# A change to a kernel

A Trainium2 kernel in Tile for eight cores. Each change is traced through the code before it is run; then its result is given, and at the end why.

## The inputs

From the reference program:

~~~python
kernel_name = 'mk_conv_preact_d1_conv_nchw8_9882b9'
_drawn_inputs = setup_float32
def setup_float32(seed: int = 0):
    np.random.seed(seed)
    _w = jnp.asarray
    def _rec_inputs():
        import jax
        import jax.numpy as jnp
        _gk = jax.random.key(0)
        x = -0.000125 + 0.9999 * jax.random.normal(jax.random.fold_in(_gk, 1), (32, 8, 256, 512), jnp.float32)
        return x
    x = _rec_inputs()
    def _L0_conv_setup():
        import jax, jax.numpy as jnp
        import numpy as np
        T, B, N, D = (32, 8, 256, 512)
        TAU = 2.0
        VTH = 1.0
        ALPHA = 4.0
        def _spike(v):
            s = jax.nn.sigmoid(ALPHA * v)
            return s + jax.lax.stop_gradient((v > 0).astype(v.dtype) - s)
        key = jax.random.key(0)
        k0, k1, k2 = jax.random.split(key, 3)
        scale = 1.0 / np.sqrt(D)
        return {'x': jax.random.normal(k0, (T, B, N, D), jnp.float32), 'tr_mx': jnp.zeros((B, N, D), jnp.float32), 'W_lif': jax.random.normal(k1, (D, D), jnp.float32) * scale, 'b_lif': jnp.zeros((D,), jnp.float32), 'W_rec': jax.random.normal(k2, (D, D), jnp.float32) * scale, 'b_rec': jnp.zeros((D,), jnp.float32)}
    _L0_conv_all = _L0_conv_setup()
    _L0_conv_in = {k: v for k, v in _L0_conv_all.items() if k in ('tr_mx', 'W_lif', 'b_lif', 'W_rec', 'b_rec', )}
    del _L0_conv_all
    return {
        "x": x,
        "L0_conv_tr_mx": _L0_conv_in["tr_mx"],
        "L0_conv_W_lif": _L0_conv_in["W_lif"],
        "L0_conv_b_lif": _L0_conv_in["b_lif"],
        "L0_conv_W_rec": _L0_conv_in["W_rec"],
        "L0_conv_b_rec": _L0_conv_in["b_rec"],
    }
def setup_float32(seed=0):
    import zlib
    import numpy as np
    out = dict(_drawn_inputs(seed))
    spreads = {'L0_conv_tr_mx': (0.0, 0.587), 'L0_conv_b_lif': (0.0, 0.1), 'L0_conv_b_rec': (0.0, 0.1)}
    factors = {}
    for name, (base, spread) in spreads.items():
        noise = np.random.default_rng([zlib.crc32(name.encode()), seed]).standard_normal(out[name].shape)
        drawn = base * np.exp(spread * noise) if base else spread * noise
        out[name] = jnp.asarray(drawn.astype(out[name].dtype))
    for name, factor in factors.items():
        out[name] = (out[name] * factor).astype(out[name].dtype)
    return out
def setup_inputs():
    return {k: jnp.asarray(v).astype(jnp.bfloat16) for k, v in setup_float32(0).items()}
~~~

## The kernel

This version passes the check below.

~~~python
import ml_dtypes
import numpy as np
from concourse import bass, mybir
from concourse.libnrt import (
    PhysicalAddress,
    get_dma_mask_from_physical,
    logical_to_physical_core_id,
)
A = mybir.AluOpType
AF = mybir.ActivationFunctionType
ET = mybir.EngineType
BF = mybir.dt.bfloat16
F32 = mybir.dt.float32
T, B, N, D = 32, 8, 256, 512
NARM = 256
RING = 5
EARLY = 12
CHUNK = 4
BATCHES = [1, 1, 1, 1] + [2] * 14
LOCAL = 3
LEAD = 5
XT = 19
def input_shard_spec():
    return {
        "x": (None, ("core_a", "core_b"), None, None),
        "L0_conv_tr_mx": (("core_a", "core_b", "hbm"), None, None),
    }
def _consts():
    c = np.zeros((128, 40), np.float32)
    c[:, 0:32] = 2.0 ** np.arange(32)[None, :]
    c[:, 32] = 1.0
    c[65, 33] = -1.0
    return c
def _constb():
    c = np.zeros((128, 384), np.float32)
    c[:, 0:128] = np.eye(128)
    c[:, [128 + 64, 128 + 65, 128 + 96]] = -1.0
    c[:, [256 + 0, 256 + 32]] = 1.0
    return c.astype(ml_dtypes.bfloat16)
def _sel():
    s = np.zeros((8, 8, 128), np.float32)
    for r in range(8):
        s[r, 2 * (r // 2) : 2 * (r // 2) + 2, :] = 1.0 / (2 * N * D)
    return s.reshape(64, 128)
def kernel(tc, ins, outs):
    nc = tc.nc
    x, out = ins["x"], outs[0]
    consts = nc.inline_tensor(_consts(), name="gn_consts")
    constb = nc.inline_tensor(_constb(), name="gn_constb")
    seld = nc.inline_tensor(_sel(), name="gn_sel")
    pid = nc.sync.partition_id()
    own = pid % 2
    batch_of, starts = {}, []
    t0 = 0
    for j, n in enumerate(BATCHES):
        starts.append(t0)
        for t in range(t0, t0 + n):
            batch_of[t] = j
        t0 += n
    with (
        tc.tile_pool(name="const", bufs=1) as cp,
        tc.tile_pool(name="work", bufs=2) as wp,
        tc.tile_pool(name="pst", bufs=1, space=bass.MemoryType.PSUM) as pst,
        tc.tile_pool(name="ps1", bufs=2, space=bass.MemoryType.PSUM) as ps1,
        tc.tile_pool(name="ps2", bufs=2, space=bass.MemoryType.PSUM) as ps2,
        tc.tile_pool(name="pss", bufs=1, space=bass.MemoryType.PSUM) as pss,
    ):
        ring = [cp.tile([128, 8, 2 * D], BF, name=f"ring{i}") for i in range(RING)]
        recvs = {j: cp.tile([8, 2 * n], F32, name=f"recv{j}") for j, n in enumerate(BATCHES) if starts[j] >= LOCAL}
        xs, xo = {}, {}
        cst = cp.tile([128, 40], F32, name="cst")
        onesn = cp.tile([128, 128], F32, name="onesn")
        half = cp.tile([128, 32], F32, name="half")
        cbf = cp.tile([128, 384], BF, name="cbf")
        sel = cp.tile([8, 128], F32, name="sel")
        wl = cp.tile([128, 4, D], BF, name="wl")
        wr = cp.tile([128, 4, D], BF, name="wr")
        bl = cp.tile([1, D], BF, name="bl")
        br = cp.tile([128, 2, D], BF, name="br")
        lst = cp.tile([128, D], BF, name="lst")
        warm = cp.tile([128, 512], BF, name="warm")
        ident = cbf[:, 0:128]
        mem = cp.tile([128, 2 * D], BF, name="mem", tag="xx", bufs=XT)
        for t in range(T):
            if t < EARLY:
                xs[t] = cp.tile([128, 2 * D], BF, name=f"x{t}", tag="xx", bufs=XT)
            else:
                xs[t] = cp.tile([128, 2 * D], BF, name=f"x{t}")
        chunks = [list(range(t, min(T, t + CHUNK))) for t in range(EARLY, T, CHUNK)]
        def load_x(t):
            src = x[t, bass.ds(own, 1)].rearrange("o (p q) d -> p (o q d)", q=2)
            nc.sync.dma_start(out=xs[t][:], in_=src)
        def load_other(t):
            src = x[t, bass.ds(1 - own, 1)].rearrange("o (p q) d -> p (o q d)", q=2)
            xo[t] = wp.tile([128, 2 * D], BF, name=f"xo{t}", tag="xo", bufs=4)
            nc.sync.dma_start(out=xo[t][:], in_=src)
        with (
            tc.collective(
                replica_groups=[list(range(8))],
                shared_outs=[r[:] for r in ring] + [r[:] for r in recvs.values()] + [xs[t][:] for t in range(EARLY, T)],
                sems=len(recvs) + 2 * RING + 2 + len(chunks),
            ) as cc,
            tc.manual_schedule(),
        ):
            sems = list(cc.sems)
            st_sems = {j: sems.pop() for j in recvs}
            arr_sems = [sems.pop() for _ in range(RING)]
            credits = [sems.pop() for _ in range(RING)]
            fed = [sems.pop() for _ in chunks]
            told = sems.pop()
            arr_half = sems.pop()
            parts = {}
            negm, rstd, rs2, R = {}, {}, {}, {}
            def part(j, o=""):
                if (j, o) not in parts:
                    parts[j, o] = cp.tile([128, 2 * BATCHES[j]], F32, name=f"part{o}{j}")
                return parts[j, o]
            def add_up(t, src, o="", on_dve=False):
                j = batch_of[t]
                i = t - starts[j]
                p = part(j, o)[:, i : i + 1]
                if on_dve:
                    jd = wp.tile([128, 2 * D], BF, name="jd", bufs=1)
                    nc.vector.tensor_scalar(jd[:], src[:], 1.0, 0.0, op0=A.mult, op1=A.add, accum_out=p)
                else:
                    ja = wp.tile([128, 2 * D], BF, name="ja", bufs=1)
                    nc.scalar.activation(ja[:], src[:], AF.Identity, accum_out=p)
            def square_up(t, src, o=""):
                j = batch_of[t]
                n, i = BATCHES[j], t - starts[j]
                ja = wp.tile([128, 2 * D], BF, name="ja", bufs=1)
                nc.scalar.activation(ja[:], src[:], AF.Square, accum_out=part(j, o)[:, n + i : n + i + 1])
            def stats_send(j):
                n = BATCHES[j]
                loc = pss.tile([1, 2 * n], F32, name="loc", tag="st")
                nc.tensor.matmul(loc[:], cst[:, 32:33], part(j)[:], start=True, stop=True)
                mine = cp.tile([1, 2 * n], F32, name=f"mine{j}")
                nc.scalar.copy(mine[:], loc[:])
                inc = cc.remote_dma_broadcast_einops(
                    recvs[j][:], mine[:], remote_sem=st_sems[j], repeat="R p f -> S (R p) f"
                )
                cc.wait_inc(st_sems[j], inc, acquire=[recvs[j][:]])
            def stats_finish(j):
                n, s0 = BATCHES[j], starts[j]
                tot = pss.tile([128, 2 * n], F32, name="tot", tag="st")
                if s0 < LOCAL:
                    nc.tensor.matmul(tot[:], onesn[:], part(j)[:], start=True, stop=False)
                    nc.tensor.matmul(tot[:], onesn[:], part(j, "o")[:], start=False, stop=True)
                else:
                    nc.tensor.matmul(tot[:], sel[:], recvs[j][:], start=True, stop=True)
                ms = cp.tile([128, 2 * n], F32, name=f"ms{j}")
                m, e2 = ms[:, 0:n], ms[:, n : 2 * n]
                nm = cp.tile([128, n], F32, name=f"nm{j}")
                ve = cp.tile([128, n], F32, name=f"ve{j}")
                rd = cp.tile([128, n], F32, name=f"rd{j}")
                r2 = cp.tile([128, n], F32, name=f"r2{j}")
                sd = cp.tile([128, n], F32, name=f"sd{j}")
                rr = cp.tile([128, n], BF, name=f"rr{j}")
                for i in range(n):
                    t = s0 + i
                    negm[t] = nm[:, i : i + 1]
                    rstd[t] = rd[:, i : i + 1]
                    rs2[t] = r2[:, i : i + 1]
                    R[t] = rr[:, i : i + 1]
                nc.vector.tensor_copy(ms[:], tot[:])
                yield
                nc.vector.scalar_tensor_tensor(ve[:], m, -1.0, m, op0=A.mult, op1=A.mult)
                nc.vector.tensor_scalar(nm[:], m, -1.0, None, op0=A.mult)
                yield
                nc.vector.tensor_tensor(ve[:], ve[:], e2, op=A.add)
                nc.vector.tensor_copy(rr[64:128, :], ms[64:128, 0:n])
                yield
                nc.vector.tensor_scalar(ve[:], ve[:], 0.0, 1e-5, op0=A.max, op1=A.add)
                nc.vector.tensor_tensor(rr[96:128, :], ms[96:128, 0:n], rr[96:128, :], op=A.subtract)
                if n == 1:
                    nc.gpsimd.tensor_tensor(rd[:], ve[:], half[:, 0:n], op=A.pow)
                    yield
                    nc.vector.tensor_tensor(rr[0:64, :], ve[0:64, :], rd[0:64, :], op=A.mult)
                    nc.vector.tensor_tensor(sd[:], ve[:], rd[:], op=A.mult)
                    nc.vector.tensor_tensor(r2[:], rd[:], cst[:, s0 : s0 + n], op=A.mult)
                else:
                    nc.scalar.activation(sd[:], ve[:], AF.Sqrt)
                    yield
                    nc.vector.tensor_copy(rr[0:64, :], sd[0:64, :])
                    nc.vector.reciprocal(rd[:], sd[:])
                    yield
                    nc.vector.tensor_tensor(r2[:], rd[:], cst[:, s0 : s0 + n], op=A.mult)
                nc.vector.tensor_tensor(rr[32:64, :], sd[32:64, :], rr[32:64, :], op=A.subtract)
            pending = []
            def small(k=1):
                for _ in range(k):
                    while pending:
                        try:
                            next(pending[0])
                            break
                        except StopIteration:
                            pending.pop(0)
            xT, xm, p1, g = {}, {}, {}, {}
            state = {}
            def transposed(src):
                pt = pst.tile([128, 4, 256], BF, name="pt")
                for k in range(4):
                    for q in range(2):
                        nc.tensor.transpose(
                            pt[:, k, q * 128 : (q + 1) * 128], src[:, q * D + k * 128 : q * D + (k + 1) * 128], ident
                        )
                return pt
            def first(t):
                pt = transposed(xs[t])
                xT[t] = cp.tile([128, 4, 256], BF, name=f"xT{t}", tag="xx", bufs=XT)
                i = t - starts[batch_of[t]]
                total = part(batch_of[t])[:, i : i + 1]
                if t == 0:
                    nc.vector.tensor_scalar(xT[t][:], pt[:], 1.0, 0.0, op0=A.mult, op1=A.add, accum_out=total)
                else:
                    nc.scalar.activation(xT[t][:], pt[:], AF.Identity, accum_out=total)
            def center(t):
                xm[t] = wp.tile([128, 4, 256], BF, name="xm")
                nc.scalar.activation(xm[t][:], xT[t][:], AF.Identity, bias=negm[t])
            def shifted(t):
                nc.gpsimd.tensor_tensor(xs[t][:], xs[t][:], br[:].rearrange("p q d -> p (q d)"), op=A.add)
            def product_raw(t, part=range(4)):
                if t not in p1:
                    p1[t] = ps1.tile([128, 4, 256], F32, name="p1")
                for e in part:
                    for k in range(4):
                        nc.tensor.matmul(
                            p1[t][:, e, :],
                            wl[:, k, e * 128 : (e + 1) * 128],
                            xT[t][:, k, :],
                            start=(k == 0 and e % 2 == 0),
                            stop=False,
                        )
            def product_bias(t):
                for e in range(4):
                    nc.tensor.matmul(
                        p1[t][:, e, :],
                        lst[:, e * 128 : (e + 1) * 128],
                        R[t].broadcast_to([128, 256]),
                        start=False,
                        stop=(e % 2 == 1),
                    )
            def charge(t):
                Y = wp.tile([128, 4, 256], F32, name="Y", bufs=1)
                nc.vector.scalar_tensor_tensor(Y[:], p1[t][:], rs2[t], state["u"][:], op0=A.mult, op1=A.add)
                state["Y"] = Y
            def gate(t):
                g[t] = wp.tile([128, 4, 256], BF, name="g")
                nc.vector.scalar_tensor_tensor(
                    g[t][:], state["Y"][:], float(2.0 ** (t + 1)), xm[t][:], op0=A.is_le, op1=A.mult
                )
            def reset(t):
                u = wp.tile([128, 4, 256], F32, name="u", bufs=1)
                nc.vector.scalar_tensor_tensor(
                    u[:], state["Y"][:], float(2.0 ** (t + 1)), state["Y"][:], op0=A.is_le, op1=A.mult
                )
                state["u"] = u
            p2s = {}
            def second(t, halves=range(2)):
                for q in halves:
                    p2 = ps2.tile([128, D], F32, name="p2")
                    for k in range(4):
                        nc.tensor.matmul(
                            p2[:], g[t][:, k, q * 128 : (q + 1) * 128], wr[:, k, :], start=(k == 0), stop=(k == 3)
                        )
                    p2s[t, q] = p2
            def final(t, q):
                nc.vector.scalar_tensor_tensor(
                    ring[t % RING][:, 0, q * D : (q + 1) * D],
                    p2s.pop((t, q))[:],
                    rstd[t],
                    xs[t][:, q * D : (q + 1) * D],
                    op0=A.mult,
                    op1=A.add,
                )
            def phys(lg, r, par):
                return PhysicalAddress.from_phys(logical_to_physical_core_id(lg - lg % 8 + r, par, trn_type="TRN2"))
            def engines_for(me, peers):
                masks = {i: get_dma_mask_from_physical(me.phys, peers[i].phys) for i in range(1, 8)}
                engs = {}
                for i in sorted(masks, key=lambda i: bin(masks[i]).count("1")):
                    engs[i] = next(e for e in range(16) if masks[i] >> e & 1 and e not in engs.values())
                return engs
            feeds = {2 * c + 2: c for c in range(len(chunks))}
            def ship(t, half=None):
                s, nxt = t % RING, (t + 1) % RING
                slot = ring[s][:] if half is None else ring[s][:, :, half * D : (half + 1) * D]
                arrived = arr_half if half == 0 else arr_sems[s]
                for arm in tc.SwitchCoreId([ET.Pool], n=NARM):
                    lg, par = arm.logical, arm.node_id_4 & 1
                    r = lg % 8
                    peers = [phys(lg, i, par) for i in range(8)]
                    c = feeds.get(t)
                    if c is not None and r == 1:
                        mask = get_dma_mask_from_physical(arm.pa.phys, peers[0].phys)
                        for i in chunks[c]:
                            cc.remote_dma(
                                xs[i][:],
                                xo[i][:],
                                remote_sem=fed[c],
                                pid=peers[0].pnc,
                                routing_id=peers[0].rid,
                                dma_engine_mask=mask,
                            )
                    if c is not None and r == 0:
                        mask = get_dma_mask_from_physical(peers[1].phys, arm.pa.phys)
                        cc.wait_inc(
                            fed[c], len(chunks[c]) * bin(mask).count("1"), acquire=[xs[i][:] for i in chunks[c]]
                        )
                    if r != 0:
                        mask = get_dma_mask_from_physical(arm.pa.phys, peers[0].phys)
                        if t >= RING:
                            cc.wait_inc(credits[s], 1, block_collective=True)
                        cc.remote_dma(
                            slot[:, r, :],
                            slot[:, 0, :],
                            remote_sem=arrived,
                            pid=peers[0].pnc,
                            routing_id=peers[0].rid,
                            dma_engine_mask=mask,
                        )
                    else:
                        if half == 0:
                            cc.wait_entry_barrier(synchronizes=[ring[s][:]])
                        if RING <= t + 1 < T:
                            engs = engines_for(arm.pa, peers)
                            cc.remote_sem_update(
                                credits[nxt],
                                pid=peers[1].pnc,
                                routing_id=peers[1].rid,
                                dma_engine_mask=1 << engs[1],
                                release=[ring[nxt][:]],
                                local_sem=told,
                            )
                            cc.remote_dma_fused(
                                [
                                    bass.RemoteDMATransfer(
                                        dma_engine_mask=1 << engs[i],
                                        srcs=[],
                                        dsts=[
                                            bass.Dst(None, rid=peers[i].rid, pnc=peers[i].pnc, write_sem=credits[nxt].sem)
                                        ],
                                        alu_op=bass.HOSTGEN_ALU_COPY,
                                    )
                                    for i in range(2, 8)
                                ],
                                local_sem=told,
                            )
                        if t == T - 1:
                            cc.wait_inc(told, 7 * (T - RING), block_collective=True)
                        tot = sum(bin(get_dma_mask_from_physical(p.phys, peers[0].phys)).count("1") for p in peers[1:])
                        cc.wait_inc(arrived, tot, acquire=[slot])
            def store(t, half=None):
                dst = out[t].rearrange("b (p q) d -> p b (q d)", q=2)
                src = ring[t % RING][:]
                if half is not None:
                    dst, src = (v[:, :, half * D : (half + 1) * D] for v in (dst, src))
                with tc.If(pid == 0):
                    nc.sync.dma_start(out=dst, in_=src)
            nc.vector.memset(warm[:], 0.0)
            nc.vector.memset(onesn[:], 1.0 / (2 * N * D))
            nc.vector.memset(half[:], -0.5)
            wact = cp.tile([128, 8], F32, name="wact")
            nc.vector.memset(wact[:], 0.0)
            nc.scalar.dma_start(out=cbf[:], in_=constb[:, :])
            nc.scalar.dma_start(out=wl[:], in_=ins["L0_conv_W_lif"][:, :].rearrange("(k p) e -> p k e", p=128))
            nc.scalar.dma_start(out=bl[:], in_=ins["L0_conv_b_lif"][:].rearrange("(o d) -> o d", o=1))
            nc.scalar.activation(wact[:], wact[:], AF.Sqrt)
            load_x(0)
            load_other(0)
            nc.gpsimd.dma_start(out=cst[:], in_=consts[:, :])
            nc.sync.dma_start(out=mem[:], in_=ins["L0_conv_tr_mx"][0].rearrange("(p q) d -> p (q d)", q=2))
            load_x(1)
            load_other(1)
            load_x(2)
            load_other(2)
            nc.sync.dma_start(out=wr[:], in_=ins["L0_conv_W_rec"][:, :].rearrange("(k p) e -> p k e", p=128))
            nc.sync.dma_start(
                out=br[:],
                in_=ins["L0_conv_b_rec"][:].rearrange("(o q d) -> o q d", o=1, q=1).broadcast_to([128, 2, D]),
            )
            nc.sync.dma_start(out=sel[:], in_=seld[bass.ds(pid * 8, 8), :])
            for t in range(3, EARLY):
                load_x(t)
            wps = ps2.tile([128, D], F32, name="p2")
            for i in range(9):
                nc.tensor.matmul(wps[:], warm[:, 0:128], warm[:], start=True, stop=True)
            first(0)
            square_up(0, xs[0])
            add_up(0, xo[0], "o", True)
            square_up(0, xo[0], "o")
            rows = ps2.tile([128, D], F32, name="p2")
            for k in range(4):
                nc.tensor.matmul(rows[:], cbf[:, 128:256], wl[:, k, :], start=(k == 0), stop=False)
            nc.tensor.matmul(rows[:], cbf[0:1, 256:384], bl[:], start=False, stop=True)
            rowh = wp.tile([128, D], BF, name="rowh", tag="jd", bufs=1)
            nc.scalar.copy(rowh[:], rows[:])
            square_up(1, xs[1])
            product_raw(0, range(2))
            fin = stats_finish(0)
            nc.vector.scalar_tensor_tensor(lst[:], rowh[:], cst[:, 33:34], rows[:], op0=A.mult, op1=A.add)
            for _ in range(4):
                next(fin)
            memt = transposed(mem)
            u0 = wp.tile([128, 4, 256], F32, name="u", bufs=1)
            nc.scalar.activation(u0[:], memt[:], AF.Copy)
            state["u"] = u0
            product_raw(0, range(2, 4))
            add_up(1, xo[1], "o", True)
            for _ in fin:
                pass
            center(0)
            shifted(0)
            first(1)
            product_bias(0)
            square_up(1, xo[1], "o")
            square_up(2, xs[2])
            add_up(2, xo[2], "o", True)
            square_up(2, xo[2], "o")
            def paced(t):
                if t % 2 == 0 or t // 2 >= len(chunks):
                    return
                c = chunks[t // 2]
                nc.sync.keepalive_nop([nc.sync.lower_ap(xm[t][:])])
                with tc.If(pid != 0):
                    for i in c:
                        load_x(i)
                for i in c:
                    xo[i] = wp.tile([128, 2 * D], BF, name=f"xo{i}", tag="xo", bufs=4)
                with tc.If(pid == 1):
                    for i in c:
                        nc.sync.dma_start(out=xo[i][:], in_=x[i, 0].rearrange("(p q) d -> p (q d)", q=2))
            def ship_out(t, half=None):
                ship(t, half)
                store(t, half)
            def finish(t):
                pending.append(stats_finish(batch_of[t]))
                small()
            def take(t):
                if t < T:
                    first(t)
                    if t >= LOCAL:
                        square_up(t, xs[t])
            half_a, half_b = range(2), range(2, 4)
            charge(0)
            product_raw(1, half_a)
            gate(0)
            finish(1)
            product_raw(1, half_b)
            small()
            reset(0)
            small(2)
            center(1)
            second(0)
            final(0, 0)
            ship_out(0, 0)
            small()
            final(0, 1)
            small(9)
            take(2)
            product_bias(1)
            ship_out(0, 1)
            shifted(1)
            paced(1)
            charge(1)
            product_raw(2, half_a)
            take(3)
            gate(1)
            finish(2)
            product_raw(2, half_b)
            small()
            reset(1)
            small(2)
            second(1, [0])
            stats_send(3)
            second(1, [1])
            center(2)
            final(1, 0)
            small()
            final(1, 1)
            small(9)
            take(4)
            product_bias(2)
            ship_out(1)
            shifted(2)
            charge(2)
            product_raw(3, half_a)
            take(5)
            product_raw(3, half_b)
            gate(2)
            reset(2)
            second(2, [0])
            final(2, 0)
            finish(3)
            small()
            second(2, [1])
            small(2)
            center(3)
            final(2, 1)
            small(9)
            stats_send(batch_of[4])
            take(6)
            product_bias(3)
            ship_out(2)
            shifted(3)
            paced(3)
            charge(3)
            product_raw(4, half_a)
            take(7)
            product_raw(4, half_b)
            gate(3)
            reset(3)
            second(3, [0])
            final(3, 0)
            finish(4)
            small()
            second(3, [1])
            small(2)
            center(4)
            final(3, 1)
            small(9)
            stats_send(batch_of[6])
            take(8)
            product_bias(4)
            ship_out(3)
            shifted(4)
            for t in range(4, T):
                paced(t)
                fresh = t + 2 < T and starts[batch_of[t + 2]] == t + 2
                if fresh and t > 4:
                    pending.append(stats_finish(batch_of[t + 2]))
                charge(t)
                small()
                if t > 4:
                    final(t - 1, 1)
                    small()
                    ship_out(t - 1)
                if t + 1 < T:
                    product_raw(t + 1)
                    product_bias(t + 1)
                    center(t + 1)
                    shifted(t + 1)
                take(t + LEAD)
                if fresh and t == 4:
                    pending.append(stats_finish(batch_of[t + 2]))
                gate(t)
                small()
                second(t)
                reset(t)
                small()
                final(t, 0)
                small(9)
                i = t + LEAD
                if i < T and (i == T - 1 or batch_of[i + 1] != batch_of[i]):
                    stats_send(batch_of[i])
            final(T - 1, 1)
            ship_out(T - 1)
~~~

## The check

Each version is built for the chip and then run in the instruction-level simulator with its race detector on. The run must end, and the outputs must be finite and agree with the reference within bounds. A version can fail by a data race, a semaphore race, a deadlock, NaN or inf, wrong values, a read of memory that it has not written, or a refusal by the build. The simulator fills memory that was never written with NaN and refuses most reads of bytes that still belong to an earlier tile. Tile gives a tile its slot at its first write; tiles of one tag take their slots in the order in which the code first writes them, while other ready work may be reordered; a deadlock over slots is found when the kernel is built. The race detector takes semaphore waits and drains, with what follows from them, as order. Queue order serves between TensorE's matmuls and transposes, except in the row-tile case below; on another engine it does not order a compute instruction's write after an earlier compute instruction's read, whatever the distance. It also counts as data races, when nothing orders them, two engines on one PSUM bank and 32-partition quadrant, reads included; two matmuls from different row tiles of one tiling mode into one bank and quadrant; and two Pool instructions in which different Q7 cores both read or both write the same 16 partitions, the cores being counted from each operand's start partition. A wait on an engine's compute instruction covers its earlier compute instructions. Most reads of SBUF or PSUM bytes last written under another tensor's name are refused, padding included.

## Change 1, to the kernel above

~~~diff
--- before.py
+++ after.py
@@ -15,11 +15,11 @@
 NARM = 256
 RING = 5
 EARLY = 12
-CHUNK = 4
-BATCHES = [1, 1, 1, 1] + [2] * 14
-LOCAL = 3
-LEAD = 5
-XT = 19
+CHUNK = 2
+BATCHES = [1, 1] + [2] * 15
+LOCAL = 8
+LEAD = 7
+XT = 20
 def input_shard_spec():
     return {
         "x": (None, ("core_a", "core_b"), None, None),
@@ -78,7 +78,7 @@
         bl = cp.tile([1, D], BF, name="bl")
         br = cp.tile([128, 2, D], BF, name="br")
         lst = cp.tile([128, D], BF, name="lst")
-        warm = cp.tile([128, 512], BF, name="warm")
+        warm = wp.tile([128, 512], BF, name="warm", tag="ja", bufs=1)
         ident = cbf[:, 0:128]
         mem = cp.tile([128, 2 * D], BF, name="mem", tag="xx", bufs=XT)
         for t in range(T):
@@ -172,7 +172,7 @@
                 yield
                 nc.vector.tensor_scalar(ve[:], ve[:], 0.0, 1e-5, op0=A.max, op1=A.add)
                 nc.vector.tensor_tensor(rr[96:128, :], ms[96:128, 0:n], rr[96:128, :], op=A.subtract)
-                if n == 1:
+                if s0 < LOCAL:
                     nc.gpsimd.tensor_tensor(rd[:], ve[:], half[:, 0:n], op=A.pow)
                     yield
                     nc.vector.tensor_tensor(rr[0:64, :], ve[0:64, :], rd[0:64, :], op=A.mult)
@@ -281,7 +281,7 @@
                 for i in sorted(masks, key=lambda i: bin(masks[i]).count("1")):
                     engs[i] = next(e for e in range(16) if masks[i] >> e & 1 and e not in engs.values())
                 return engs
-            feeds = {2 * c + 2: c for c in range(len(chunks))}
+            feeds = {c + 4: c for c in range(len(chunks))}
             def ship(t, half=None):
                 s, nxt = t % RING, (t + 1) % RING
                 slot = ring[s][:] if half is None else ring[s][:, :, half * D : (half + 1) * D]
@@ -350,13 +350,20 @@
                             cc.wait_inc(told, 7 * (T - RING), block_collective=True)
                         tot = sum(bin(get_dma_mask_from_physical(p.phys, peers[0].phys)).count("1") for p in peers[1:])
                         cc.wait_inc(arrived, tot, acquire=[slot])
+            pieces = []
             def store(t, half=None):
+                slot = ring[t % RING][:]
                 dst = out[t].rearrange("b (p q) d -> p b (q d)", q=2)
-                src = ring[t % RING][:]
-                if half is not None:
-                    dst, src = (v[:, :, half * D : (half + 1) * D] for v in (dst, src))
                 with tc.If(pid == 0):
-                    nc.sync.dma_start(out=dst, in_=src)
+                    for i in range(2 if half is None else 1):
+                        if half is None:
+                            part = (slice(None), slice(4 * i, 4 * i + 4), slice(None))
+                        else:
+                            part = (slice(None), slice(None), slice(half * D, half * D + D))
+                        if len(pieces) >= 2:
+                            nc.sync.keepalive_nop([nc.sync.lower_ap(pieces[-2])])
+                        nc.sync.dma_start(out=dst[part], in_=slot[part])
+                        pieces.append(dst[part])
             nc.vector.memset(warm[:], 0.0)
             nc.vector.memset(onesn[:], 1.0 / (2 * N * D))
             nc.vector.memset(half[:], -0.5)
@@ -380,7 +387,9 @@
                 in_=ins["L0_conv_b_rec"][:].rearrange("(o q d) -> o q d", o=1, q=1).broadcast_to([128, 2, D]),
             )
             nc.sync.dma_start(out=sel[:], in_=seld[bass.ds(pid * 8, 8), :])
-            for t in range(3, EARLY):
+            load_x(3)
+            load_other(3)
+            for t in range(4, EARLY):
                 load_x(t)
             wps = ps2.tile([128, D], F32, name="p2")
             for i in range(9):
@@ -417,10 +426,13 @@
             square_up(2, xs[2])
             add_up(2, xo[2], "o", True)
             square_up(2, xo[2], "o")
+            add_up(3, xo[3], "o", True)
+            for t in range(4, 7):
+                load_other(t)
             def paced(t):
-                if t % 2 == 0 or t // 2 >= len(chunks):
+                if t < 3 or t - 3 >= len(chunks):
                     return
-                c = chunks[t // 2]
+                c = chunks[t - 3]
                 nc.sync.keepalive_nop([nc.sync.lower_ap(xm[t][:])])
                 with tc.If(pid != 0):
                     for i in c:
@@ -436,11 +448,19 @@
             def finish(t):
                 pending.append(stats_finish(batch_of[t]))
                 small()
-            def take(t):
-                if t < T:
-                    first(t)
-                    if t >= LOCAL:
+            def square_own(*ts):
+                for t in ts:
+                    if t < T:
                         square_up(t, xs[t])
+            def square_other(t):
+                square_up(t, xo[t], "o")
+            def take(*ts):
+                for t in ts:
+                    if t < T:
+                        first(t)
+            def tell(t):
+                if t < T and t >= LOCAL and (t == T - 1 or batch_of[t + 1] != batch_of[t]):
+                    stats_send(batch_of[t])
             half_a, half_b = range(2), range(2, 4)
             charge(0)
             product_raw(1, half_a)
@@ -451,107 +471,184 @@
             reset(0)
             small(2)
             center(1)
-            second(0)
+            second(0, [0])
+            take(2)
+            second(0, [1])
+            square_own(3)
+            square_other(3)
+            load_other(7)
             final(0, 0)
             ship_out(0, 0)
             small()
             final(0, 1)
             small(9)
-            take(2)
             product_bias(1)
             ship_out(0, 1)
             shifted(1)
-            paced(1)
             charge(1)
             product_raw(2, half_a)
             take(3)
             gate(1)
+            shifted(2)
             finish(2)
             product_raw(2, half_b)
             small()
             reset(1)
             small(2)
+            center(2)
             second(1, [0])
-            stats_send(3)
+            square_own(4)
+            take(4)
+            square_other(4)
             second(1, [1])
-            center(2)
             final(1, 0)
-            small()
+            add_up(4, xo[4], "o", True)
+            small(9)
+            product_bias(2)
             final(1, 1)
+            ship_out(1)
+            charge(2)
+            product_raw(3)
+            product_bias(3)
+            shifted(3)
+            square_own(5)
+            take(5)
+            gate(2)
+            small()
+            reset(2)
+            square_other(5)
+            center(3)
+            second(2)
+            final(2, 0)
+            add_up(5, xo[5], "o", True)
+            shifted(4)
+            charge(3)
+            final(2, 1)
+            ship_out(2)
+            paced(3)
+            product_raw(4, half_a)
+            finish(4)
+            take(6)
+            square_own(6)
+            gate(3)
+            small()
+            product_raw(4, half_b)
+            reset(3)
+            center(4)
+            small(2)
+            second(3)
+            square_other(6)
+            small()
+            final(3, 0)
             small(9)
-            take(4)
-            product_bias(2)
-            ship_out(1)
-            shifted(2)
-            charge(2)
-            product_raw(3, half_a)
-            take(5)
-            product_raw(3, half_b)
-            gate(2)
-            reset(2)
-            second(2, [0])
-            final(2, 0)
-            finish(3)
-            small()
-            second(2, [1])
+            product_bias(4)
+            shifted(5)
+            add_up(6, xo[6], "o", True)
+            square_own(7)
+            take(7)
+            charge(4)
+            final(3, 1)
+            ship_out(3)
+            product_raw(5)
+            product_bias(5)
+            square_other(7)
+            gate(4)
+            reset(4)
+            center(5)
+            take(8)
+            square_own(8)
+            second(4)
+            add_up(7, xo[7], "o", True)
+            final(4, 0)
+            shifted(6)
+            take(9)
+            square_own(9)
+            paced(4)
+            charge(5)
+            final(4, 1)
+            ship_out(4)
+            paced(5)
+            product_raw(6, half_a)
+            finish(6)
+            tell(9)
+            gate(5)
+            small()
+            product_raw(6, half_b)
+            reset(5)
+            center(6)
             small(2)
-            center(3)
-            final(2, 1)
+            take(10)
+            square_own(10)
+            second(5)
+            small()
+            final(5, 0)
             small(9)
-            stats_send(batch_of[4])
-            take(6)
-            product_bias(3)
-            ship_out(2)
-            shifted(3)
-            paced(3)
-            charge(3)
-            product_raw(4, half_a)
-            take(7)
-            product_raw(4, half_b)
-            gate(3)
-            reset(3)
-            second(3, [0])
-            final(3, 0)
-            finish(4)
-            small()
-            second(3, [1])
+            product_bias(6)
+            shifted(7)
+            take(11)
+            square_own(11)
+            charge(6)
+            final(5, 1)
+            ship_out(5)
+            paced(6)
+            product_raw(7)
+            product_bias(7)
+            tell(11)
+            gate(6)
+            reset(6)
+            center(7)
+            take(12)
+            square_own(12)
+            second(6)
+            final(6, 0)
+            shifted(8)
+            take(13)
+            square_own(13)
+            charge(7)
+            final(6, 1)
+            ship_out(6)
+            paced(7)
+            product_raw(8)
+            tell(13)
+            gate(7)
+            reset(7)
+            take(14)
+            square_own(14)
+            finish(8)
             small(2)
-            center(4)
-            final(3, 1)
+            second(7)
+            small(2)
+            final(7, 0)
             small(9)
-            stats_send(batch_of[6])
-            take(8)
-            product_bias(4)
-            ship_out(3)
-            shifted(4)
-            for t in range(4, T):
-                paced(t)
+            product_bias(8)
+            center(8)
+            shifted(9)
+            for t in range(8, T):
                 fresh = t + 2 < T and starts[batch_of[t + 2]] == t + 2
-                if fresh and t > 4:
+                if fresh:
                     pending.append(stats_finish(batch_of[t + 2]))
                 charge(t)
                 small()
-                if t > 4:
-                    final(t - 1, 1)
-                    small()
-                    ship_out(t - 1)
+                final(t - 1, 1)
+                small()
+                ship_out(t - 1)
+                paced(t)
                 if t + 1 < T:
                     product_raw(t + 1)
                     product_bias(t + 1)
-                    center(t + 1)
-                    shifted(t + 1)
+                if t + 2 < T:
+                    shifted(t + 2)
+                tell(t - 1 + LEAD)
                 take(t + LEAD)
-                if fresh and t == 4:
-                    pending.append(stats_finish(batch_of[t + 2]))
+                square_own(t + LEAD)
                 gate(t)
                 small()
                 second(t)
+                if t + 1 < T:
+                    center(t + 1)
                 reset(t)
                 small()
                 final(t, 0)
                 small(9)
-                i = t + LEAD
-                if i < T and (i == T - 1 or batch_of[i + 1] != batch_of[i]):
-                    stats_send(batch_of[i])
             final(T - 1, 1)
             ship_out(T - 1)
~~~

### Trace

1. The hunks in order.
 - Constants: CHUNK 2, BATCHES `[1, 1] + [2] * 15`, LOCAL 8, LEAD 7, XT 20. They touch tag "xx", `recvs`, the semaphore count and the number of chunks.
 - `warm` moves to pool `wp`, tag "ja", one slot.
 - `stats_finish` takes the Pool `pow` branch on `s0 < LOCAL`, so n may be 2 there.
 - `feeds` becomes `{c + 4: c}`.
 - `store` writes two pieces of four batches, with a `keepalive_nop` on the piece two back.
 - Prologue: `load_other(3)`, `add_up(3, ...)`, `load_other(4..6)`; `paced` uses chunk t-3.
 - `take` is split into `take`, `square_own`, `square_other`, `tell`.
 - The hand-written schedule now runs to t=7, and the loop starts at 8.

2. Counts. 2 + 15*2 = 32 steps. Starts are 0,1,2,4,6,8,...,30. Batches 0 to 4 are local (t=0..7), which leaves 12 `recvs`. Chunks: 12..31 by 2, so 10. Semaphores: 12+10+2+10 = 34, against 15+10+2+5 = 32 before. The list is popped 12+5+5+10+1+1 = 34 times, so it matches.

3. SBUF per partition.
 - Large tiles in KiB: ring 80, xx 20*2 = 40, x12..x31 40, wl 4, wr 4, bl 1, br 2, lst 1, xo 8, jd 2, ja 2, xm 4, Y 4, u 4, g 4. Sum 200 KiB = 204800 B.
 - cst 160, onesn 512, half 128, cbf 768, sel 512, wact 32: 2112 B.
 - Small tiles: 12 recv, 22 part, 12 mine, 7*17 = 119, so 165. At 32 B each that is 5280 B.
 - Total 212192 B, against about 208 KiB (about 212,800 B), the usable figure the Trainium skill gives on its SBUF page. It fits by about 600 B if small tiles take 32 B. The old total on the same rule is 211552 B. The padding rule is not in the code, so a small risk stays.

4. Does `warm` in "ja" collide? It is memset at [128,512] and read by nine matmuls on those same bytes. The first `ja` write is `square_up(0, xs[0])`, after the matmuls in code. It waits for PE to release the slot, and PE waits only for the DVE memset. Closed.

5. Is every statistic complete before its `stats_finish` starts? The generator body runs at its first `next`.
 - Batch 2 (2,3): `take(2)`, `square_own(3)`, `square_other(3)` and `take(3)` precede `finish(2)`; squares of 2 and both `add_up`s are in the prologue.
 - Batch 3 (4,5): `add_up(5, ...)` comes before `charge(3)`; `finish(4)` follows `product_raw(4, half_a)`.
 - Batch 4 (6,7): `add_up(7, ...)` comes before `final(4, 0)`; `finish(6)` follows `paced(5)`.
 - Shared batches: `tell(9)`, `tell(11)` and `tell(13)` each follow that step's take and square. In the loop t=9 gives `tell(15)`, whose take was at t=8; t=25 gives `tell(31)`. That makes twelve sends for twelve `recvs`.

6. Is the n=2 `pow` branch legal and right? `half[:, 0:n]` lies within [128,32], all operands are SBUF fp32, and `rd = ve^-0.5`. `rr[0:64]` and `sd` are `ve*rd`, and `r2` uses `cst[:, s0 : s0 + n]`. `tot` is the sum of two matmuls, own plus other, over [128,4]. `onesn` scales by 1/(2*N*D), the same value `sel` holds. Values agree.

7. Are `negm` and `R` written before use? `center(2)` follows `finish(2)` and three more steps; `nm` is written in the second. `center(4)` follows `finish(4)` plus one `small()`, enough for `nm`; `center(6)` likewise. `product_bias(2)`, `(4)`, `(6)` and `(8)` each follow `small(9)`. In the loop at t=8 batch 10/11 is queued and drained by `small(9)`; `product_bias(10)` comes at t=9. Closed.

8. `shifted` overwrites `xs[t]`. Do the raw reads come first? For 2: `square_up(2, xs[2])` and `take(2)` are before. For 3 to 9: take and `square_own` are before each. In the loop `shifted(t + 2)` at t=8 touches 10, taken earlier; at t=13 it touches 15, taken at t=8. Each t is shifted once: 0,1,2,...,9, then 10..31.

9. Tag "xo", four slots. xo0..xo3 fill them. `load_other(4..6)` follow the reads of 0..2; `load_other(7)` follows `add_up(3, ...)` and `square_other(3)`. `paced(3)` creates 12,13 after the reads of 4,5. `paced(4)` creates 14,15 after `add_up(7, ...)`. `paced(5)` reuses the slots of 12,13, after `ship_out(4)`, where `feeds[4] = 0` sends them. `paced(6)` follows ship 5, and `paced(8)` follows ship 7. The last, `paced(12)`, is sent at ship 13.

10. Does core 0 have its fed inputs in time? `take(12)` follows ship 5, and chunk 0 is acquired in ship 4. `take(14)` follows ship 6, chunk 1 in ship 5. For loop t, `take(t+7)` needs ship (t-5)//2+4, which is at most t-1. The wait value is `len(chunks[c])` times the mask's bit count, equal to what two transfers send.

11. Tag "xx", 20 slots: 13 for mem and x0..x11. `take(7)` is the 21st tile; by then mem, xT0..xT4 and x0..x2 have all had their last readers. At t=8 the live ones are x8..x11 and xT9..xT15, eleven. No slot waits on a later instruction.

12. PSUM: 1+4+2+1 = 8 banks, unchanged. `product_raw(t)` follows `charge(t-2)` everywhere; `second(t)` follows both finals of t-1, e.g. `final(4, 1)` before `second(5)`. `take(2)` uses a separate tag from `second(0, [0])` and `second(0, [1])`. `loc` and `tot` are copied out in the step that fills them.

13. xm, Y, u, g: `center(5)` reuses xm[3], read by `gate(3)` and by the nop of `paced(3)`, both earlier. Each `paced(t)` finds its xm: `center(8)` precedes the loop, and `center(9)` is in t=8. `reset(t)` follows `charge(t)`, and every charge follows the previous reset.

14. `store`: `pieces` starts empty. Halves 0 and 1 of step 0 append without a wait; `store(1)` waits on each of those in turn. Thereafter each nop names a DMA from an earlier `store`, so none waits on a later one. The slices tile [128, 8, 1024] exactly. The local name `part` is confined to `store`. How the builder takes a DRAM view in `lower_ap`, inside an `If`, is not printed; the nop elsewhere names an SBUF tile.

15. Can cores wait on each other? All cores issue ships and stats sends in one order. Core 0's ship(t) waits for peers' ship(t). Peers at t >= 5 wait for a credit issued in core 0's ship(t-1), which waits for the store of step t-5+... correction: the slot nxt = (t-1)+1 held step t-5, whose store was queued long before. The Pool `pow` of `finish(6)` comes after ship 4, which needs nothing later. No cycle.

16. Weighing. No read lacks an earlier write, no slot or semaphore count disagrees, and orders match across cores. The riskiest new access is the reuse of `xo` slots under the halved chunks, closed by `ship_out(4)` standing before `paced(5)`. The remaining doubts are the narrow SBUF margin and the nop on a DRAM view. The forecast is a pass.

Verdict before the run: it passes the check (chance of passing: 77 in 100).

### Result

The version passed the check.

## Why change 1 passed

A near version deadlocked:

~~~text
concourse.bass_interp.DeadlockException: Deadlock detected!
Tile xo4_207 (needed by I-208, InstDMACopy from kernel.py::96) is waiting for a slot of tag 'xo' of pool 'work' (bufs=4); all of that tag's slots are held by xo0_190, xo1_195, xo2_198, xo3_204.
If the tiles on a line above must be live at the same time, raise bufs= for their tag or give some of them another tag.
Core 0, ins I-209, InstDMACopy from kernel.py::92 deadlocked waiting for instruction I-208, InstDMACopy from kernel.py::96 to start in instruction I-209
Core 0, ins I-211, InstDMACopy from kernel.py::96 deadlocked waiting for instruction I-208, InstDMACopy from kernel.py::96 to start in instruction I-211
[cut]
~~~

From that version to this one (the hunks that bear on the fault; 9 others are left out):

~~~diff
--- before.py
+++ after.py
@@ -388,8 +388,7 @@
             )
             nc.sync.dma_start(out=sel[:], in_=seld[bass.ds(pid * 8, 8), :])
-            for t in range(3, LOCAL):
-                load_x(t)
-                load_other(t)
-            for t in range(LOCAL, EARLY):
+            load_x(3)
+            load_other(3)
+            for t in range(4, EARLY):
                 load_x(t)
             wps = ps2.tile([128, D], F32, name="p2")
@@ -429,8 +428,10 @@
             square_up(2, xo[2], "o")
             add_up(3, xo[3], "o", True)
+            for t in range(4, 7):
+                load_other(t)
             def paced(t):
-                if t % 2 == 0 or t // 2 >= len(chunks):
+                if t < 3 or t - 3 >= len(chunks):
                     return
-                c = chunks[t // 2]
+                c = chunks[t - 3]
                 nc.sync.keepalive_nop([nc.sync.lower_ap(xm[t][:])])
                 with tc.If(pid != 0):
@@ -475,4 +476,6 @@
             second(0, [1])
             square_own(3)
+            square_other(3)
+            load_other(7)
             final(0, 0)
             ship_out(0, 0)
~~~

The easiest place to break was tag `xo`: four slots, eight tiles xo0 to xo7 before the fed chunks. Once all of a tag's slots are held, a new tile's first write waits until an old tile's readers are done, so under `tc.manual_schedule()` those readers must not themselves depend on anything queued behind that write.

The near version loaded both parities in `for t in range(3, LOCAL):`, ahead of every reader. The message says xo4's load, I-208, waits for a slot while xo0 to xo3 hold all four, and that I-209 and I-211 cannot start until I-208 does. The rest is cut. Likely the cycle closes like this: `first(0)` writes xT0 in tag `xx`, whose tiles are first written in code order, after x5 to x11; those loads stand behind I-208, and `add_up(0, xo[0], "o", True)`, which xo0's release needs, comes after `first(0)`.

The passing version loads only xo3 there, finishes x4 to x11, and places `for t in range(4, 7):` with `load_other(t)` after `add_up(3, xo[3], "o", True)`, past all readers of xo0 to xo2. `load_other(7)` follows `square_other(3)`, xo3's last reader. The rule on slots and tag order comes from the stated check; the message shows the shortage. The kernel before the change loaded only xo0 to xo2 in the prologue.

The trace in hindsight. The forecast was right. Step 9 decided it: "`load_other(4..6)` follow the reads of 0..2; `load_other(7)` follows `add_up(3, ...)` and `square_other(3)`". It did not ask how tag `xx` links x5 to x11 with xT0, which likely closes the near version's cycle, and step 16 named the later `paced(5)` reuse as riskiest instead. One sentence of step 15 is false: "Core 0's ship(t) waits for peers' ship(t)". The call `cc.wait_inc(arrived, tot, acquire=[slot])` only declares the count and holds no engine; it is core 0's later accesses to the slot, such as the DMA in `store`, that wait for the peers. The step's conclusion, no cycle, does not suffer, since less waits than it assumed.

The pass settles for the build two open doubts: the space margin of step 3 (recounted 204800 + 2112 + 5280 = 212192 bytes against about 212,800, if small tiles take 32 bytes) and the nop on a DRAM view in step 14, whose handling by the builder rested on unprinted lines. It settles nothing about a chip.

To carry over. When loads are hoisted into a prologue, count the tiles of each tag against its slots at that point, and check that the old tiles' readers do not depend, through queue order or another tag's first-write order, on loads queued behind the waiting one.
